# Conditioned LSTM with residual, then a shared and routed expert mixture

A Trainium2 kernel in raw Bass, and a series of changes to it. Each change is traced through the code, then its result is given.

The kernel runs an LSTM over 1024 steps, 16 tiles of `TS` = 64, starting from the hidden state `condT`. After each tile it adds the residual and applies a shared expert in eight chunks and eight gated routed experts. In the recurrence the tensor engine adds split fp16 products onto seeds that the vector engine writes into four PSUM gate banks, the scalar engine takes the tanh functions, and the Pool engine stages seeds in pieces of eight steps and forms the residual input. The first tile's input projection goes through the list `first_banks`, one product per gate block, and the vector engine copies each product into `xw`. All ordering between engines is by hand-written semaphores, among them `s_xwp0` and `s_xwc0` for that projection, `s_scale` for the weight scales, `s_staged` for the seeds and `s_link` for chains on the vector engine.

## The inputs

The reference program's inputs, by name, type and shape:

~~~text
x: float32 [2, 1024, 256]
cond_1024: float32 [2, 256]
L0_cond_Wx: float32 [256, 1024]
L0_cond_Wh: float32 [256, 1024]
L0_cond_b: float32 [1024]
L1_cond_W_router: float32 [8, 512]
L1_cond_router_bias: float32 [8]
L1_cond_s_w1: float32 [2, 512, 256]
L1_cond_s_w3: float32 [2, 512, 256]
L1_cond_s_w2: float32 [2, 256, 512]
L1_cond_r_w1: float32 [8, 256, 256]
L1_cond_r_w2: float32 [8, 256, 256]
~~~

## The kernel

This version passes the check below. Parts that the changes do not touch are left out, as marked.

~~~python
from contextlib import ExitStack
import numpy as np
import concourse.bass as bass
from concourse import mybir
ALU = mybir.AluOpType
ACT = mybir.ActivationFunctionType
F32 = mybir.dt.float32
F16 = mybir.dt.float16
U32 = mybir.dt.uint32
AX = mybir.AxisListType
P = 128
B, T, D = 2, 1024, 256
KC = D // P
H4 = 4 * D
MC = H4 // P
HC = KC * B
GATES = MC * B
G, F, O, I = range(4)
PARTS = 2
LOW_COPIES, HIGH_COPIES = 12, 7
APART = 16
EARLY = 2
BESIDE = 384
LO = 2.0 ** 12
NTOK = B * T
BANK = 512
TS = 64
TT = TS * B
NT = T // TS
HS = 8
PIECES = TS // HS
NE = 8
FSH = 1024
NQ = FSH // P
HR = 256
RC = HR // P
F_OF, G_OF, C_OF = 1, 2, 3
I_OF, O_OF = 1, 2
TF_OF, TO_OF, TC_OF = 1, 2, 3
LOGITS = 1
LT = 3
UP1 = {3 * q + 2: q for q in range(NQ)}
UP3 = {3 * q + 3: q for q in range(NQ)}
SILU = {3 * q + 3: q for q in range(NQ)}
TIMES = {3 * q + 4: q for q in range(NQ)}
DOWN_SH = {3 * q + 7 if q < NQ - 1 else 3 * q + 8: q for q in range(NQ)}
SPREAD = {26: (0, 1), 34: (2, 3), 43: (4, 5), 47: (6,), 49: (7,)}
ROUTED = (27, 30, 35, 39, 44, 48, 52, 56)
UP_R0 = {s: e for e, s in enumerate(ROUTED)}
UP_R1 = {s + 1: e for e, s in enumerate(ROUTED)}
GATE = {s + 2: e for e, s in enumerate(ROUTED)}
DOWN_R0 = {s + 2: e for e, s in enumerate(ROUTED[1:] + (ROUTED[-1] + 2,))}
DOWN_R1 = {s + 1: e for s, e in DOWN_R0.items()}
LAST = max(DOWN_R1)
MF = MC // 2
XW_FIRST = [(1, m) for m in range(MC)] + [(n, m) for n in range(2, NT) for m in range(MF)]
TERMS = ((0, 0), (0, 1), (1, 0))
PIECES_XW = [(m, c, j) for m in range(MF, MC) for c in range(KC) for j in range(len(TERMS))]
PER = KC * len(TERMS)
XW = {0: PIECES_XW[:PER], 4: PIECES_XW[PER:2 * PER]}
XW.update({5 + i: [p] for i, p in enumerate(PIECES_XW[2 * PER:])})
XW_END = {s: p[-1][0] for s, p in XW.items() if p[-1][1:] == (KC - 1, len(TERMS) - 1)}
XMAX_N = 256
NX, NW = KC * NTOK // XMAX_N, KC * H4 // XMAX_N
MAX_OF = NX + NW
TOP_ROW = MAX_OF + 2
SCALES = MAX_OF + 9
HI = {SCALES + 7 + i: i for i in range(NW)}
LO_OF = {SCALES + 8 + i: i for i in range(2 * NW)}
SPLIT_HI, SPLIT_LO = (60, 21), ((61, 63), (23, 26))
STAGE_AT = 6
WARM_UP, ROW_AT, ALL_AT = 20, 2, 3
FILL_STEP = 8
ROUTER, ROUTER_AT = 26, 4
BETWEEN = (5, 8, 11, 14)
EDGE = {0: 2, 1: 1, TS - 1: 3}
LATE_BANKS, LAG, WARM = 5, 2, 8
def router_at(s):
    return s - ROUTER_AT + sum(b < s for b in BETWEEN)
def cond_resid_kernel(nc, xT, condT, wx, wh, bT, wr, rb, sw1, sw3, sw2, rw1, rw2, eye, iota, outT):
    with ExitStack() as ctx:
        def sb(name, shape, dt=F32):
            return ctx.enter_context(nc.sbuf_tensor(name, shape, dt))
        def sem(name):
            return ctx.enter_context(nc.semaphore(name))
        def bank(name, n=1):
            return ctx.enter_context(nc.psum_tensor(name, [P, n * BANK], F32))
        gates = bank("gates", 4)
        up_sh, up_rt, acc_lg, xw_next = (bank(n) for n in ("up_sh", "up_rt", "acc_lg", "xw_next"))
        def beside(q, n, at=BESIDE):
            return gates[:, q * BANK + at:q * BANK + at + n]
# ... lines 92 to 128 left out
        ones = sb("ones", [1, P])
        wh_row, wh_top = up_rt[0:1, 0:2 * P], xw_next[:, 0:1]
        x_row, x_top = acc_lg[0:1, 0:2 * P], acc_lg[:, 2 * P:2 * P + 2]
        scale = sb("scale", [P, 4, 3])
        tops, s_wh, s_wx, s_xin = scale[:, 0, :], scale[:, 3, 0:1], scale[:, 3, 1:2], scale[:, 3, 2:3]
        sc = sb("sc", [P, 7])
        unit, two_unit, to_tanh, half_lo, s_wh_lo, wh_g, wh_g_lo = (sc[:, j:j + 1] for j in range(7))
        xw_scale = sb("xw_scale", [P, 2])
        largest = sb("largest", [P, MAX_OF])
        first_banks = (*(gates[:, q * BANK:(q + 1) * BANK] for q in (G, F)), up_sh, up_rt, xw_next, gates[:, O * BANK:(O + 1) * BANK])
        wh_times_lo = xw[:, TS * GATES:TS * GATES + KC * H4].rearrange("p (k n) -> p k n", k=KC)
        hw0 = sb("hw0", [P, GATES])
        hh = sb("hh", [P, KC, 2, B], F16)
        h_lo, h_hi = hh[:, :, 0, :], hh[:, :, 1, :]
        h32 = sb("h32", [P, 2, HS, HC])
        seeds = sb("seeds", [P, 2, HS, GATES, PARTS])
        part_fac = sb("part_fac", [P, HC, PARTS])
        addend = sb("addend", [P, HC, 3])
        c_now = sb("c_now", [P, HC])
        to = sb("to", [P, HC])
        to1 = sb("to1", [P, HC])
        tpart = sb("tpart", [P, NE])
# ... lines 151 to 166 left out
        def late(j, n=1):
            return xw[:, j * TT:(j + n) * TT]
# ... lines 169 to 190 left out
        s_up, s_up3, s_act = sem("up_for_scalar"), sem("up_w3_done"), sem("activated")
        s_hs, s_hr = sem("shared_hidden_step"), sem("routed_hidden_ready")
        s_dn = sem("mixture_summed")
        s_gb, s_second = sem("late_gates_spread"), sem("second_half_finished")
        s_fin, s_st, s_free = sem("tile_finished"), sem("tile_stored"), sem("output_buffer_free")
        def wx_slice(w, i, n):
            w = w[:].rearrange("p k g -> p (k g)")
            return w[:, i * KC * H4 // n:(i + 1) * KC * H4 // n]
        def first_slot(m):
            return first_banks[m % len(first_banks)][:, 0:TT]
        def take_back(eng, s, n):
            eng.wait_ge(s, n)
            eng.sem_inc(s, -n)
        block = ctx.enter_context(nc.Block())
        @block.sync
        def _(sp):
            sp.dma_start(wh_sb[:, 0, :], wh[:, 0, :]).then_inc(s_lw0, 16)
            for dst, src in ((wh_sb[:, 1, :], wh[:, 1, :]), (cond_sb[:], condT)):
                sp.dma_start(dst, src).then_inc(s_lw, 16)
            for dst, src in ((b_sb[:], bT), (x_sb[:, :, 0:TT], xT[:, :, 0:TT]), (wx_sb[:], wx)):
                sp.dma_start(dst, src).then_inc(s_xw0, 16)
            for dst, src in ((wr_sb[:], wr), (rb_sb[:], rb), (iota_sb[:], iota)):
                sp.dma_start(dst, src).then_inc(s_in, 16)
            sp.dma_start(x_sb[:, :, TT:NTOK], xT[:, :, TT:NTOK]).then_inc(s_x, 16)
            for dst, src in ((sw1_sb, sw1), (sw3_sb, sw3), (sw2_sb, sw2), (rw1_sb, rw1), (rw2_sb, rw2)):
                sp.dma_start(dst[:], src).then_inc(s_mw, 16)
            for n in range(NT - 1):
                sp.sem_inc(s_free, 1)
# ... lines 219 to 222 left out
            sp.wait_ge(s_fin, 1)
            sp.dma_start(outT[:, 0, (NT - 1) * TT:NTOK], osb[:, 0, :]).then_inc(s_st, 16)
            sp.wait_ge(s_st, 16 * KC)
        @block.gpsimd
        def _(pool):
            g = nc.gpsimd
            g.memset(x_sb[:, :, NTOK:NTOK + 2 * TT], 0.0).then_inc(s_added, 1)
            g.memset(xw[:, T * GATES:(T + TS) * GATES], 0.0).then_inc(s_added, 1)
            pool.wait_ge(s_added, 1)
            g.tensor_tensor(x_new[:, 0, 0:B], x_sb[:, 0, NTOK:NTOK + B], x_sb[:, 0, NTOK + B:NTOK + 2 * B], ALU.add).then_inc(s_added, 1)
            pool.wait_ge(s_xwc0, MC + 1)
            take_back(pool, s_added, 3)
            def stage(q, first):
                g.tensor_tensor(seeds[:, q % 2, :, :, 1].rearrange("p s g -> p (s g)"), xw[:, first],
                                unit.broadcast_to([P, HS * GATES]), ALU.mult).then_inc(s_staged, 1)
            def piece(q, tile):
                pool.wait_ge(s_piece, 2 * q + 1)
                first = tile * (TS * GATES) + ((q + 1) * HS + 1) * GATES
                stage(q + 1, slice(first, first + HS * GATES))
                pool.wait_ge(s_piece, 2 * q + 2)
                g.tensor_tensor(h_part[:, q % 2].rearrange("p k (s b) -> p k s b", b=B),
                                h32[:, q % 2, :, :].rearrange("p s (k b) -> p k s b", b=B),
                                half_lo.rearrange("p (k s b) -> p k s b", k=1, s=1).broadcast_to([P, KC, HS, B]),
                                ALU.mult).then_inc(s_added, 1)
                pool.wait_ge(s_added, 2 * q + 1)
                g.tensor_tensor(x_new[:, :, q * HS * B:(q + 1) * HS * B], h_part[:, q % 2],
                                x_sb[:, :, tile * TT + q * HS * B:tile * TT + (q + 1) * HS * B], ALU.add).then_inc(s_added, 1)
            def finish():
                pool.wait_ge(s_added, 2 * PIECES)
                g.tensor_copy(xt[:], x_new[:]).then_inc(s_xt, 1)
                take_back(pool, s_piece, 2 * PIECES)
                take_back(pool, s_added, 2 * PIECES)
            pool.wait_ge(s_scale, 5)
            stage(0, slice(GATES, (HS + 1) * GATES))
            for q in range(PIECES):
                piece(q, 0)
            finish()
            for it in range(1, NT - 1):
                for q in range(PIECES):
                    piece(q, it)
                finish()
            for q in range(PIECES - 1):
                piece(q, NT - 1)
        @block.scalar
        def _(act):
            activation = nc.scalar.activation
            nc.scalar.dma_start(eye_sb[:], eye).then_inc(s_eye, 16)
            nc.scalar.preload_act_table(ACT.Gelu)
            for dst, src, by in ((wh_hi[:, :, 0:D], wh_sb[:, :, 0:D], wh_g), (wh_times_lo[:, :, 0:D], wh_sb[:, :, 0:D], wh_g_lo),
                                 (wh_hi[:, :, D:H4], wh_sb[:, :, D:H4], s_wh),
                                 (wh_times_lo[:, :, D:2 * D], wh_sb[:, :, D:2 * D], s_wh_lo),
                                 (wh_small[:], wh_hi[:, :, 2 * D:H4], 1.0 / LO)):
                if by is wh_g:
                    act.wait_ge(s_scale, 2)
                if by is s_wh:
                    act.wait_ge(s_scale, 4)
                if dst.dtype is F16 and src.dtype is F16:
                    act.wait_ge(s_hi, 4)
                activation(dst, src, ACT.Identity, scale=by).then_inc(s_hi, 1)
            act.wait_ge(s_scale, 6)
            by_unit = nc.scalar.alloc_register("by_unit")
            nc.scalar.reg_load(by_unit, to_tanh[0:1, :].bitcast(U32))
            def last_of(sums):
                return sums.rearrange("p (c j) -> p c j", j=PARTS)[:, :, PARTS - 1]
            def lstm(s):
                act.wait_ge(s_sum, 3 * s + F_OF)
                activation(tf, last_of(f_sum), ACT.Tanh, scale=by_unit).then_inc(s_tanh, 1)
                act.wait_ge(s_sum, 3 * s + G_OF)
                activation(addend[:, :, 0:2], last_of(g_sum).rearrange("p (c o) -> p c o", o=1).broadcast_to([P, HC, 2]),
                           ACT.Tanh, scale=by_unit).then_inc(s_scan, 1)
                act.wait_ge(s_mulio, 2 * s + I_OF)
                activation(fac[:, :, 1], i_sum, ACT.Tanh, scale=by_unit).then_inc(s_scan, 1)
                act.wait_ge(s_mulio, 2 * s + O_OF)
                activation(to[:], o_sum, ACT.Tanh, scale=by_unit).then_inc(s_tanh, 1)
                act.wait_ge(s_sum, 3 * s + C_OF)
                activation(tc, cs[:, :, 2], ACT.Tanh, scale=0.5).then_inc(s_tanh, 1)
            def first_tile(s):
                if s < len(XW_FIRST):
                    n, m = XW_FIRST[s]
                    if s == 0:
                        act.wait_ge(s_lo, 3)
                    act.wait_ge(s_xwp, s + 1)
                    activation(xw[:, n * TS * GATES:(n + 1) * TS * GATES].rearrange("p (t g) -> p t g", g=GATES)[:, :, m * B:(m + 1) * B],
                               xw_first[s % 2].rearrange("p (t b) -> p t b", b=B), ACT.Identity,
                               bias=b_twice[:, m:m + 1] if m < KC else b_sb[:, m:m + 1], scale=2.0 if m < KC else 1.0).then_inc(s_xwe, 1)
                if s in HI:
                    if HI[s] == 0:
                        act.wait_ge(s_wxs, 1)
                    activation(wx_slice(wx_part[0], HI[s], NW), wx_slice(wx_sb, HI[s], NW), ACT.Identity, scale=s_wx).then_inc(s_hi, 1)
            def mixture(s, xw_at=None):
                if s == LT:
                    act.wait_ge(s_lc, 1)
                    activation(rt[:, 1, :], rt[:, 0, :], ACT.Tanh, scale=-1.0 / 64).then_inc(s_lt, 1)
                if s in UP1:
                    act.wait_ge(s_up, UP1[s] + 1)
                    activation(th[:], a1, ACT.Tanh, scale=0.5).then_inc(s_act, 1)
                if s in XW_END and xw_at is not None:
                    m = XW_END[s]
                    act.wait_ge(s_xwp, m - MF + 1)
                    activation(xw_at[:, :, m * B:(m + 1) * B], xw_next[:, 0:TT].rearrange("p (t b) -> p t b", b=B), ACT.Identity,
                               bias=b_sb[:, m:m + 1], scale=xw_scale[:, 0:1]).then_inc(s_xwe, 1)
                if s in UP_R1:
                    act.wait_ge(s_up, NQ + UP_R1[s] + 1)
                    activation(ge[:], up_rt[:, 0:RC * TT].rearrange("p (c t) -> p c t", c=RC), ACT.Gelu).then_inc(s_act, 1)
            def split_hi(tile):
                activation(x_part[0][:], x_sb[:, :, (tile + 2) * TT:(tile + 3) * TT], ACT.Identity, scale=s_xin).then_inc(s_parts, 1)
            for s in range(TS):
                lstm(s)
# ... lines 331 to 336 left out
            for it in range(1, NT):
# ... lines 338 to 347 left out
                take_back(act, s_lc, 1)
            act.wait_ge(s_lc, 1)
            activation(rt[:, 1, :], rt[:, 0, :], ACT.Tanh, scale=-1.0 / 64).then_inc(s_lt, 1)
            for e in range(NE):
                act.wait_ge(s_up, e + 1)
                activation(late_ge[e], late_up[e].rearrange("p (c t) -> p c t", c=RC), ACT.Gelu).then_inc(s_act, 1)
            for q in range(NQ):
                act.wait_ge(s_up, NE + q + 1)
                activation(late_th[q], late_up[NE + q][:, 0:TT], ACT.Tanh, scale=0.5).then_inc(s_act, 1)
            act.wait_ge(s_second, 1)
            nc.scalar.dma_start(outT[:, 1, (NT - 1) * TT:NTOK], osb[:, 1, :]).then_inc(s_st, 16)
        @block.vector
        def _(dve):
            v = nc.vector
            done = [0]
            def by_batch(columns):
                return columns.rearrange("p (k b) -> p k b", b=B)
            def link(ins):
                done[0] += 1
                ins.then_inc(s_link, 1)
                dve.wait_ge(s_link, done[0])
            def power(stage, at, top):
                dve.wait_ge(s_link, done[0])
                if stage == 0:
                    ins = v.tensor_scalar(scale[:, 0, at], top, 2.0 ** -40, None, ALU.max)
                if stage == 1:
                    ins = v.tensor_scalar(scale[:, 1, at].bitcast(U32), scale[:, 0, at].bitcast(U32), 0x7F800000, None, ALU.bitwise_and)
                if stage == 2:
                    ins = v.reciprocal(scale[:, 2, at], scale[:, 1, at])
                if stage == 3:
                    ins = v.tensor_scalar(scale[:, 3, at], scale[:, 2, at], 2.0 ** 13, None, ALU.mult)
                done[0] += 1
                ins.then_inc(s_link, 1)
            v.memset(x_part[1][:], 0.0).then_inc(s_warm, 1)
            link(v.memset(wx_part[1][:, 0, 0:BESIDE], 0.0))
            link(v.memset(seeds[:], 0.0))
            link(v.memset(part_fac[:, :, 0], 0.0))
            link(v.memset(part_fac[:, :, 1], 1.0 / LO))
            link(v.memset(ones[:], 1.0))
            link(v.memset(c_now[:], 0.0))
            link(v.memset(half_lo, 0.5 / LO))
            link(v.memset(hh[:], 0.0))
            dve.wait_ge(s_lw0, 16)
            v.tensor_reduce(wmax[:, 0:1], wh_sb[:, 0, :], AX.X, ALU.max, apply_absolute_value=True).then_inc(s_setup, 1)
            dve.wait_ge(s_lw, 32)
            v.tensor_reduce(wmax[:, 1:2], wh_sb[:, 1, :], AX.X, ALU.max, apply_absolute_value=True).then_inc(s_setup, 1)
            dve.wait_ge(s_row, 1)
            v.tensor_reduce(largest_of[:, 0:1], wh_row, AX.X, ALU.max).then_inc(s_one, 1)
            dve.wait_ge(s_top, 1)
            for stage in range(3):
                power(stage, slice(0, 1), wh_top)
            dve.wait_ge(s_link, done[0])
            for dst, by in ((wh_g, 2.0), (wh_g_lo, 2.0 * LO), (s_wh, 1.0), (s_wh_lo, LO), (unit, 2.0)):
                v.tensor_scalar(dst, scale[:, 2, 0:1], 2.0 ** 13 * by, None, ALU.mult).then_inc(s_scale, 1)
            link(v.tensor_scalar(two_unit, scale[:, 2, 0:1], 2.0 ** 15, None, ALU.mult))
            v.reciprocal(to_tanh, two_unit).then_inc(s_scale, 1)
            dve.wait_ge(s_xwp0, 1)
            link(v.memset(fac, 1.0))
            link(v.memset(fac[:, :, 0], 0.0))
            link(v.tensor_copy(hw0[:], acc_lg[:, 0:GATES]))
            link(v.tensor_scalar(hw0[:, 0:HC], hw0[:, 0:HC], 2.0, None, ALU.mult))
            v.tensor_copy(cexp[:].rearrange("p k (t b) -> p k t b", b=B),
                          cond_sb[:].rearrange("p (k o b) -> p k o b", k=KC, o=1).broadcast_to([P, KC, TS, B])).then_inc(s_cond, 1)
            dve.wait_ge(s_xw0, 48)
            link(v.tensor_scalar(b_twice[:], b_sb[:, 0:KC], 2.0, None, ALU.mult))
            def first_xw(m):
                dve.wait_ge(s_xwp0, m + 2)
                v.tensor_scalar(xw[:, 0:TS * GATES].rearrange("p (t g) -> p t g", g=GATES)[:, :, m * B:(m + 1) * B],
                                first_slot(m).rearrange("p (t b) -> p t b", b=B),
                                b_sb[:, m:m + 1], 2.0 if m < KC else 1.0, ALU.add, ALU.mult).then_inc(s_xwc0, 1)
            def lo_of(lo, hi, at):
                dve.wait_ge(s_hi, at)
                v.scalar_tensor_tensor(wh_lo[:, :, lo:hi], wh_hi[:, :, lo:hi], -LO, wh_times_lo[:, :, lo:hi],
                                       ALU.mult, ALU.add).then_inc(s_lo, 1)
            for m in range(MC):
                first_xw(m)
                if m == 1:
                    lo_of(0, D, 2)
                if m == 2:
                    dve.wait_ge(s_hi, 3)
                    v.scalar_tensor_tensor(wh_lo[:, :, 2 * D:H4], wh_sb[:, :, 2 * D:H4], s_wh, wh_hi[:, :, 2 * D:H4],
                                           ALU.mult, ALU.subtract).then_inc(s_lo, 1)
                if m == 5:
                    lo_of(D, 2 * D, 4)
            dve.wait_ge(s_xwc0, MC)
            v.tensor_tensor(xw[:, 0:GATES], xw[:, 0:GATES], hw0[:], ALU.add).then_inc(s_xwc0, 1)
            dve.wait_ge(s_xwc0, MC + 1)
            first_seed = gates.rearrange("p (q n) -> p q n", n=BANK)[:, :, 0:HC * PARTS].rearrange("p q (c j) -> p q c j", j=PARTS)
            v.tensor_scalar(first_seed[:, :, :, 1], xw[:, 0:GATES].rearrange("p (q c) -> p q c", c=HC), unit, None,
                            ALU.mult).then_inc(s_hhi, 1)
            v.memset(hw0[:], 0.0).then_inc(s_hlo, 1)
            dve.wait_ge(s_staged, 1)
            lg, nl, e, num, dn, sg, mask, t0, t1, t2 = (rt[:, j, :] for j in range(10))
            total, guarded, inverse, weight, share, half = (den[:, j:j + 1] for j in range(6))
            def router(n, tile, ch):
                if n == 0:
                    dve.wait_ge(s_lt, tile)
                elif n not in (1, 20, 21, 23):
                    dve.wait_ge(s_chain, ch[0])
                ch[0] += 1
                if n == 0:
                    ins = v.tensor_scalar(num, nl, 1.0, None, ALU.add)
                if n == 1:
                    ins = v.tensor_scalar(dn, nl, -1.0, 1.0, ALU.mult, ALU.add)
# ... lines 452 to 496 left out
            def mixture(s, tile, ch):
                acts, ups = (tile - 1) * (NQ + NE), (tile - 1) * NQ
                if s == LOGITS:
                    dve.wait_ge(s_lg, tile + 1)
                    ch[0] += 1
                    v.tensor_tensor(t0, logits, tpart[:], ALU.add).then_inc(s_chain, 1)
                    dve.wait_ge(s_chain, ch[0])
                    v.tensor_scalar(lg, t0, 80.0, -80.0, ALU.min, ALU.max).then_inc(s_lc, 1)
                if s in SILU:
                    q = SILU[s]
                    dve.wait_ge(s_act, acts + q + 1)
                    v.scalar_tensor_tensor(uu[:, q % 2, :], th[:], 1.0, a1, ALU.add, ALU.mult).then_inc(s_hs, 1)
                if s in TIMES:
                    q = TIMES[s]
                    dve.wait_ge(s_up3, ups + q + 1)
                    dve.wait_ge(s_hs, 2 * q + 1)
                    v.scalar_tensor_tensor(hid_sh[:, q % 2, :], uu[:, q % 2, :], 1.0 / 16, a3, ALU.mult, ALU.mult).then_inc(s_hs, 1)
                if s in GATE:
                    ex = GATE[s]
                    dve.wait_ge(s_act, acts + NQ + ex + 1)
                    v.tensor_tensor(hid_rt[:, ex % 2, :, :], ge[:], gb_ps[ex % 4].rearrange("p (c t) -> p c t", c=1).broadcast_to(
                        [P, RC, TT]), ALU.mult).then_inc(s_hr, 1)
                if s in BETWEEN:
                    router(router_at(s) + 1, tile, ch)
                for c, step in enumerate((LAST, LAST + 1)):
                    if s == step:
                        if c == 0:
                            dve.wait_ge(s_dn, tile)
                            dve.wait_ge(s_free, tile)
                        v.tensor_tensor(osb[:, c, :], acc[:, c * TT:(c + 1) * TT], xt[:, c, :], ALU.add).then_inc(s_fin, 1)
            def summed(dst, q):
                return v.tensor_tensor_scan(dst, part_fac[:].rearrange("p c j -> p (c j)"), parts[q], 0.0, ALU.mult, ALU.add)
            def lstm(s, tile, ch=None, final=False):
                piece, at = s // HS, s % HS
                n = tile * TS + s
                dve.wait_ge(s_mul, 2 * n + F_OF)
                summed(f_sum, F).then_inc(s_sum, 1)
                dve.wait_ge(s_mul, 2 * n + G_OF)
                summed(g_sum, G).then_inc(s_sum, 1)
                dve.wait_ge(s_tanh, 3 * n + TF_OF)
                v.scalar_tensor_tensor(addend[:, :, 2], tf, 1.0, c_now[:], ALU.add, ALU.mult).then_inc(s_scan, 1)
                dve.wait_ge(s_scan, 3 * n + 3)
                v.tensor_tensor_scan(cs.rearrange("p c j -> p (c j)"), fac.rearrange("p c j -> p (c j)"),
                                     addend[:].rearrange("p c j -> p (c j)"), 0.0, ALU.mult, ALU.add).then_inc(s_sum, 1)
                if final:
                    for c in range(KC):
                        v.scalar_tensor_tensor(x_new[:, c, TT - HS * B:TT - B].rearrange("p (s b) -> p s b", b=B),
                                               h32[:, piece % 2, 0:HS - 1, c * B:(c + 1) * B], half_lo,
                                               x_sb[:, c, NTOK - HS * B:NTOK - B].rearrange("p (s b) -> p s b", b=B),
                                               ALU.mult, ALU.add).then_inc(s_xt, 1)
                else:
                    v.tensor_copy(gf_seed, seeds[:, piece % 2, at, 0:O * HC, :].rearrange("p (q c) j -> p q (c j)", c=HC))
                if ch is not None and ROUTER_AT <= s < ROUTER_AT + ROUTER - len(BETWEEN):
                    router(router_at(s), tile, ch)
                dve.wait_ge(s_tanh, 3 * n + TO_OF)
                v.tensor_scalar(to1[:], to[:], 1.0, LO, ALU.add, ALU.mult).then_inc(s_own, 1)
                v.tensor_copy(parts[O], seeds[:, piece % 2, at, O * HC:I * HC, :].rearrange("p c j -> p (c j)"))
                dve.wait_ge(s_tanh, 3 * n + TC_OF)
                if not final:
                    v.scalar_tensor_tensor(h_hi, by_batch(to[:]), 1.0, by_batch(tc), ALU.add, ALU.mult).then_inc(s_hhi, 1)
                h_now = h32[:, piece % 2, at, :]
                dve.wait_ge(s_own, 2 * n + 1)
                v.tensor_tensor(h_now, to1[:], tc, ALU.mult).then_inc(s_own, 1)
                if final:
                    dve.wait_ge(s_own, 2 * n + 2)
                    v.scalar_tensor_tensor(x_new[:, :, TT - B:TT], by_batch(h_now), half_lo, x_sb[:, :, NTOK - B:NTOK],
                                           ALU.mult, ALU.add).then_inc(s_xt, 1)
                    return
                if at == HS - 1:
                    dve.wait_ge(s_staged, tile * PIECES + piece + 2)
                v.tensor_scalar(c_now[:], cs[:, :, 2], 0.5, None, ALU.mult)
                dve.wait_ge(s_own, 2 * n + 2)
                v.scalar_tensor_tensor(h_lo, h_hi, -LO, by_batch(h_now), ALU.mult, ALU.add).then_inc(s_hlo, 1)
                v.tensor_copy(parts[I], seeds[:, piece % 2, at, I * HC:GATES, :].rearrange("p c j -> p (c j)")).then_inc(s_seeded, 1)
                if at in (STAGE_AT, HS - 1):
                    dve.sem_inc(s_piece, 1)
            def first_tile(s):
                if s == 0:
                    dve.wait_ge(s_lg, 1)
                    link(v.tensor_copy(tpart[:], logits))
                    dve.wait_ge(s_x, 16)
                if s < MAX_OF:
                    k, t = divmod(s * XMAX_N, NTOK)
                    src = x_sb[:, k, t:t + XMAX_N] if s < NX else wx_slice(wx_sb, s - NX, NW)
                    v.tensor_reduce(largest[:, s:s + 1], src, AX.X, ALU.max, apply_absolute_value=True).then_inc(s_xmax, 1)
                if s == MAX_OF:
                    dve.wait_ge(s_xmax, MAX_OF)
                    v.tensor_reduce(wmax[:, 2:3], largest[:, NX:MAX_OF], AX.X, ALU.max).then_inc(s_setup, 1)
                    v.tensor_reduce(wmax[:, 3:4], largest[:, 0:NX], AX.X, ALU.max).then_inc(s_setup, 1)
                if s == TOP_ROW + 3:
                    dve.wait_ge(s_row, 2)
                    v.tensor_reduce(largest_of[:, 1:3], x_row.rearrange("p (j n) -> p j n", j=2), AX.X, ALU.max).then_inc(s_one, 1)
                if s == SCALES:
                    dve.wait_ge(s_top, 2)
                    power(0, slice(1, 3), x_top)
                if s == SCALES + 1:
                    dve.wait_ge(s_link, done[0])
                    done[0] += 1
                    v.tensor_scalar(scale[:, 0, 2:3], scale[:, 0, 2:3], 1.0, None, ALU.add).then_inc(s_link, 1)
                if SCALES + 2 <= s < SCALES + 5:
                    power(s - SCALES - 1, slice(1, 3), x_top)
                if s == SCALES + 5:
                    dve.wait_ge(s_link, done[0])
                    done[0] += 1
                    v.tensor_tensor(xw_scale[:, 1:2], s_wx, s_xin, ALU.mult).then_inc(s_link, 1)
                if s == SCALES + 6:
                    dve.wait_ge(s_link, done[0])
                    v.reciprocal(xw_scale[:, 0:1], xw_scale[:, 1:2]).then_inc(s_wxs, 1)
                if s in LO_OF:
                    i = LO_OF[s]
                    dve.wait_ge(s_hi, 5 + i // 2 + 1)
                    v.scalar_tensor_tensor(wx_slice(wx_part[1], i, 2 * NW), wx_slice(wx_sb, i, 2 * NW), s_wx,
                                           wx_slice(wx_part[0], i, 2 * NW), ALU.mult, ALU.subtract).then_inc(s_lo, 1)
            def split_lo(k, tile):
                dve.wait_ge(s_parts, tile + 1)
                ins = v.scalar_tensor_tensor(x_part[1][:, k, :], x_sb[:, k, (tile + 2) * TT:(tile + 3) * TT], s_xin,
                                             x_part[0][:, k, :], ALU.mult, ALU.subtract)
                if k == KC - 1:
                    ins.then_inc(s_xpart, 1)
# ... lines 616 to 628 left out
            def late_link(ins, wait=True):
                late_done[0] += 1
                ins.then_inc(s_chain, 1)
                if wait:
                    dve.wait_ge(s_chain, late_done[0])
            dve.wait_ge(s_lg, NT + 1)
            late_link(v.tensor_tensor(t0, logits, tpart[:], ALU.add))
            v.tensor_scalar(lg, t0, 80.0, -80.0, ALU.min, ALU.max).then_inc(s_lc, 1)
            dve.wait_ge(s_lt, NT)
            late_link(v.tensor_scalar(num, nl, 1.0, None, ALU.add), False)
            late_link(v.tensor_scalar(dn, nl, -1.0, 1.0, ALU.mult, ALU.add))
# ... lines 640 to 662 left out
            def shared(q):
                dve.wait_ge(s_act, late_acts + NE + q + 1)
                v.scalar_tensor_tensor(late_uu[q], late_th[q], 1.0, late_up[NE + q][:, 0:TT], ALU.add, ALU.mult).then_inc(s_hs, 1)
                dve.wait_ge(s_hs, 2 * q + 1)
                v.scalar_tensor_tensor(late_hs[q], late_uu[q], 1.0 / 16, late_up[NE + q][:, TT:2 * TT], ALU.mult, ALU.mult).then_inc(s_hs, 1)
            def routed(e):
                dve.wait_ge(s_gb, 1)
                v.tensor_tensor(late_hr[e], late_ge[e], late_gb[e].rearrange("p (c t) -> p c t", c=1).broadcast_to([P, RC, TT]),
                                ALU.mult).then_inc(s_hr, 1)
            for q in range(NQ):
# ... lines 673 to 676 left out
                if 1 <= q < NQ - 1:
                    routed(q - 1)
            dve.wait_ge(s_free, NT)
            dve.wait_ge(s_dn, NT)
            for c in range(KC):
                v.tensor_tensor(osb[:, c, :], acc[:, c * TT:(c + 1) * TT], x_new[:, c, :], ALU.add).then_inc((s_fin, s_second)[c], 1)
        @block.tensor
        def _(pe):
            mm = nc.tensor.matmul
            def copies(q, m, n):
                at = gates[:, q * BANK:q * BANK + n * APART].rearrange("p (r w) -> p r w", w=APART)
                return at[:, :, m * B * PARTS:(m + 1) * B * PARTS].rearrange("p r (b j) -> p r b j", j=PARTS)
# ... lines 689 to 715 left out
            def beside_up(n):
                for j in range(n):
                    mm(up_sh[:, TT:BANK], wh_hi[:, 0, j * P:(j + 1) * P], wh_hi[:, 1, 0:BANK - TT], start=True, stop=True)
            def product(ps, w, at):
                for c in range(KC):
                    last = mm(ps, w[:, c, at:at + P], xt[:, c, :], start=(c == 0), stop=(c == KC - 1))
                return last
# ... lines 723 to 727 left out
            def mixture(s, tile):
                if s == LOGITS:
                    take_back(pe, s_xt, 1)
                    for c in range(KC):
                        last = mm(logits, xt[:, c, :], wr_sb[:, c, :], start=(c == 0), stop=(c == KC - 1))
                    last.then_inc(s_lg, 1)
                if s in UP1:
                    q = UP1[s]
                    if q >= 1:
                        pe.wait_ge(s_hs, 2 * q - 1)
                    product(a1, sw1_sb, q * P).then_inc(s_up, 1)
                if s in UP3:
                    q = UP3[s]
                    if q >= 1:
                        pe.wait_ge(s_hs, 2 * q)
                    product(a3, sw3_sb, q * P).then_inc(s_up3, 1)
                if s in DOWN_SH:
                    q = DOWN_SH[s]
                    pe.wait_ge(s_hs, 2 * q + 2)
                    down(sw2_sb[:, q, :], hid_sh[:, q % 2, :], q == 0, False)
                if s in SPREAD:
                    if SPREAD[s][0] == 0:
                        take_back(pe, s_gate, 1)
                        pe.wait_ge(s_hs, 2 * NQ - 1)
                    else:
                        pe.wait_ge(s_hr, sum(at < s for at in GATE))
                    for ex in SPREAD[s]:
                        mm(gb_ps[ex % 4], gfull[:, ex:ex + 1].broadcast_to([P, P]), eye_sb[:], start=True, stop=True)
                if s in UP_R0:
                    ex = UP_R0[s]
                    if ex >= 1:
                        pe.wait_ge(s_hr, ex)
                    else:
                        pe.wait_ge(s_hs, 2 * NQ)
                    product(up_rt[:, 0:TT], rw1_sb, ex * HR)
                if s in UP_R1:
                    ex = UP_R1[s]
                    product(up_rt[:, TT:2 * TT], rw1_sb, ex * HR + P).then_inc(s_up, 1)
                for step, half_of in ((DOWN_R0, 0), (DOWN_R1, 1)):
                    if s in step:
                        ex = step[s]
                        pe.wait_ge(s_hr, ex + 1)
                        last = down(rw2_sb[:, ex * RC + half_of, :], hid_rt[:, ex % 2, half_of, :], False, s == LAST)
                        if s == LAST:
                            last.then_inc(s_dn, 1)
                if tile < NT:
                    copied = len(XW_FIRST) + (tile - 1) * (MC - MF)
                    if s == 0:
                        take_back(pe, s_xpart, 1)
                    for m, c, j in XW.get(s, []):
                        first, final = (c, j) == (0, 0), (c, j) == (KC - 1, len(TERMS) - 1)
                        if first:
                            pe.wait_ge(s_xwe, copied + m - MF)
                        of_w, of_x = TERMS[j]
                        last = mm(xw_next[:, 0:TT], wx_part[of_w][:, c, m * P:(m + 1) * P], x_part[of_x][:, c, :],
                                  start=first, stop=final)
                        if final:
                            last.then_inc(s_xwp, 1)
            pe.wait_ge(s_link, 1)
            for q in range(4):
                mm(gates[:, q * BANK:q * BANK + BESIDE], wx_part[1][:, 0, 0:P], wx_part[1][:, 0, 0:BESIDE], start=True, stop=True)
            pe.wait_ge(s_warm, 1)
            def zeros(n):
                for _ in range(n):
                    mm(up_sh[:, 0:KC * TT], x_part[1][:, 0, :], x_part[1][:].rearrange("p k t -> p (k t)"), start=True, stop=True)
            zeros(WARM_UP)
            def to_row(row, j, at):
                return mm(row[:, j * P:(j + 1) * P], wmax[:, at:at + 1], eye_sb[:], start=True, stop=True)
            def to_all(top, at, n):
                mm(top, ones[:], largest_of[:, at:at + n], start=True, stop=True).then_inc(s_top, 1)
# ... lines 798 to 806 left out
                    pe.wait_ge(s_one, 1)
                    to_all(wh_top, 0, 1)
                for c in range(KC):
                    last = mm(acc_lg[:, m * B:(m + 1) * B], wh_sb[:, c, m * P:(m + 1) * P],
                              cond_sb[:, c * B:(c + 1) * B], start=(c == 0), stop=(c == KC - 1))
            last.then_inc(s_xwp0, 1)
            pe.wait_ge(s_scale, 1)
            pe.wait_ge(s_xw0, 48)
            for m in range(MC):
                if m >= len(first_banks):
                    pe.wait_ge(s_xwc0, m - len(first_banks) + 1)
                for c in range(KC):
                    last = mm(first_slot(m), wx_sb[:, c, m * P:(m + 1) * P], x_sb[:, c, 0:TT],
                              start=(c == 0), stop=(c == KC - 1))
                last.then_inc(s_xwp0, 1)
            pe.wait_ge(s_in, 16 * 3)
            pe.wait_ge(s_cond, 1)
            for c in range(KC):
                last = mm(logits, cexp[:, c, :], wr_sb[:, KC + c, :], start=(c == 0), stop=(c == KC - 1))
            last.then_inc(s_lg, 1)
            def lstm(s, tile):
                blocks = [(m, c) for m in range(KC) for c in range(KC)]
                n = tile * TS + s
                pe.wait_ge(s_hhi, n + 1)
                low(F)
                low(G)
                one_column(O, blocks[:EARLY // 2])
                pe.wait_ge(s_hlo, n + 1)
                high(F, 1).then_inc(s_mul, 1)
                high(G, HIGH_COPIES).then_inc(s_mul, 1)
                pe.wait_ge(s_seeded, n)
                one_column(I, blocks)
                and_low(I, 1).then_inc(s_mulio, 1)
                one_column(O, blocks[EARLY // 2:])
                and_low(O, 1).then_inc(s_mulio, 1)
            def first_tile(s):
                if s < len(XW_FIRST):
                    n, m = XW_FIRST[s]
                    if s >= 2:
                        pe.wait_ge(s_xwe, s - 1)
                    for c in range(KC):
                        last = mm(xw_first[s % 2], wx_sb[:, c, m * P:(m + 1) * P], x_sb[:, c, n * TT:(n + 1) * TT],
                                  start=(c == 0), stop=(c == KC - 1))
                    last.then_inc(s_xwp, 1)
                if s == TOP_ROW:
                    pe.wait_ge(s_setup, 4)
                    to_row(x_row, 0, 2)
                if s == TOP_ROW + 1:
                    to_row(x_row, 1, 3).then_inc(s_row, 1)
                if s == TOP_ROW + 5:
                    pe.wait_ge(s_one, 2)
                    to_all(x_top, 1, 2)
            for s in range(TS):
                if s == 0:
                    pe.wait_ge(s_xwc0, 5)
                    zeros(FILL_STEP)
                    pe.wait_ge(s_hhi, 1)
                    pe.sem_inc(s_mul, 2)
                    pe.sem_inc(s_mulio, 2)
# ... lines 866 to 869 left out
                        pe.wait_ge(s_hi, 5)
                    lstm(s, 0)
                first_tile(s)
            pe.wait_ge(s_mw, 16 * 5)
            pe.wait_ge(s_lo, 3 + len(LO_OF))
            for it in range(1, NT):
                for s in range(TS):
                    lstm(s, it)
                    mixture(s, it)
                    if s in EDGE and (it, s) != (NT - 1, TS - 1):
                        beside_up(EDGE[s])
                take_back(pe, s_hs, 2 * NQ)
                take_back(pe, s_hr, NE)
            late_acts = (NT - 1) * (NQ + NE)
            beside_up(WARM)
            def late_product(ps, w, at):
                for c in range(KC):
                    last = mm(ps, w[:, c, at:at + P], x_new[:, c, :], start=(c == 0), stop=(c == KC - 1))
                return last
            def routed_up(e):
                if e >= LATE_BANKS:
# ... lines 891 to 915 left out
            for c in range(KC):
                last = mm(logits, x_new[:, c, :], wr_sb[:, c, :], start=(c == 0), stop=(c == KC - 1))
            last.then_inc(s_lg, 1)
            for e in range(NE):
                routed_up(e)
# ... lines 921 to 934 left out
def kernel(x, cond_1024, L0_cond_Wx, L0_cond_Wh, L0_cond_b, L1_cond_W_router, L1_cond_router_bias,
# ... lines 936 to 938 left out
    def rows(a):
        a = np.asarray(a)
        return np.ascontiguousarray(a.reshape(a.shape[0] // P, P, -1).transpose(1, 0, 2))
    def gate_order(a):
        i, f, o, g = np.split(np.asarray(a), 4, axis=-1)
        return np.concatenate([g, f, o, i], axis=-1)
# ... lines 945 to 962 left out
    args = [nc.dram_tensor(n, a.shape, mybir.dt.from_np(a.dtype), kind="ExternalInput").ap() for n, a in arrays.items()]
    args.append(nc.dram_tensor("outT", (P, KC, NTOK), F32, kind="ExternalOutput").ap())
# ... lines 965 to 969 left out
~~~

## The check

Each version is built for the chip and then run in the instruction-level simulator with its race detector on. The run must end, and the outputs must be finite and agree with the reference within bounds. A version can fail by a data race (a PSUM bank conflict among them), a semaphore race, a deadlock, NaN or inf, wrong values, a read of memory that it has not written, or a refusal by the build. The simulator fills memory that was never written with NaN and refuses most reads of bytes that still belong to an earlier tile.

## Change 1, to the kernel above

~~~diff
--- before.py
+++ after.py
@@ -69,8 +69,8 @@
 LO_OF = {SCALES + 8 + i: i for i in range(2 * NW)}
 SPLIT_HI, SPLIT_LO = (60, 21), ((61, 63), (23, 26))
 STAGE_AT = 6
-WARM_UP, ROW_AT, ALL_AT = 20, 2, 3
-FILL_STEP = 8
+WARM_UP, ROW_AT, ALL_AT = 28, 3, 5
+FILL_X, FILL_STEP = 8, 16
 ROUTER, ROUTER_AT = 26, 4
 BETWEEN = (5, 8, 11, 14)
 EDGE = {0: 2, 1: 1, TS - 1: 3}
@@ -135,7 +135,7 @@
         unit, two_unit, to_tanh, half_lo, s_wh_lo, wh_g, wh_g_lo = (sc[:, j:j + 1] for j in range(7))
         xw_scale = sb("xw_scale", [P, 2])
         largest = sb("largest", [P, MAX_OF])
-        first_banks = (*(gates[:, q * BANK:(q + 1) * BANK] for q in (G, F)), up_sh, up_rt, xw_next, gates[:, O * BANK:(O + 1) * BANK])
+        first_banks = (up_sh, up_rt, xw_next, gates[:, O * BANK:(O + 1) * BANK])
         wh_times_lo = xw[:, TS * GATES:TS * GATES + KC * H4].rearrange("p (k n) -> p k n", k=KC)
         hw0 = sb("hw0", [P, GATES])
         hh = sb("hh", [P, KC, 2, B], F16)
~~~

The change lengthens the warm-up and filler matmuls, moves `ROW_AT` and `ALL_AT` later, and takes gate banks `G` and `F` out of `first_banks`, leaving four. Two things are to be checked: whether each of the four banks has been read by `first_xw` before a matmul writes it again, and whether the `first_seed` columns of `gates` carry the `has_written` bits that the later accumulation needs.

`MC` is 1024 / 128 = 8, and `first_slot(m)` is bank `m % 4`, columns 0 to 127. Products 4 to 7 wait at `pe.wait_ge(s_xwc0, m - len(first_banks) + 1)` for counts 1 to 4, and each `first_xw(m)` raises `s_xwc0` once, in order, so product m + 4 follows the read of slot m. The next writer of `up_sh` is `zeros(FILL_STEP)`, behind `pe.wait_ge(s_xwc0, 5)`. Slot 4, the last one in `up_sh`, is that fifth count. The steps' matmuls reach the other three banks only after `pe.wait_ge(s_hhi, 1)`, a count that the vector engine raises after `s_xwc0` 9. The earlier reads of `wh_row` in `up_rt` and `wh_top` in `xw_next` precede the `s_scale` count awaited before product 0. Each slot is read before its bank is rewritten.

The seeds lie in the first `HC * PARTS` = 8 columns of each gate bank. The opening loop `for q in range(4):` writes columns 0 to 383 of all four banks with `start=True`, which sets those bits, and products no longer enter `G` and `F`. Bank `O` takes products 3 and 7. Each clears the bank's bits and sets columns 0 to 127, the seeds included. The Trainium skill's page "PSUM — Partial Sum Buffer" says vector writes change no bits, so `first_seed` lies on set bits in every bank.

Verdict: it passes the check.

Result: the version passed the check.

## Change 2, to the kernel above

~~~diff
--- before.py
+++ after.py
@@ -135,7 +135,7 @@
         unit, two_unit, to_tanh, half_lo, s_wh_lo, wh_g, wh_g_lo = (sc[:, j:j + 1] for j in range(7))
         xw_scale = sb("xw_scale", [P, 2])
         largest = sb("largest", [P, MAX_OF])
-        first_banks = (*(gates[:, q * BANK:(q + 1) * BANK] for q in (G, F)), up_sh, up_rt, xw_next, gates[:, O * BANK:(O + 1) * BANK])
+        first_banks = (up_sh, up_rt, xw_next, gates[:, O * BANK:(O + 1) * BANK])
         wh_times_lo = xw[:, TS * GATES:TS * GATES + KC * H4].rearrange("p (k n) -> p k n", k=KC)
         hw0 = sb("hw0", [P, GATES])
         hh = sb("hh", [P, KC, 2, B], F16)
@@ -197,7 +197,8 @@
             w = w[:].rearrange("p k g -> p (k g)")
             return w[:, i * KC * H4 // n:(i + 1) * KC * H4 // n]
         def first_slot(m):
-            return first_banks[m % len(first_banks)][:, 0:TT]
+            n = len(first_banks)
+            return first_banks[m % n][:, m // n * TT:(m // n + 1) * TT]
         def take_back(eng, s, n):
             eng.wait_ge(s, n)
             eng.sem_inc(s, -n)
@@ -367,7 +368,6 @@
                 ins.then_inc(s_link, 1)
                 dve.wait_ge(s_link, done[0])
             def power(stage, at, top):
-                dve.wait_ge(s_link, done[0])
                 if stage == 0:
                     ins = v.tensor_scalar(scale[:, 0, at], top, 2.0 ** -40, None, ALU.max)
                 if stage == 1:
@@ -376,8 +376,7 @@
                     ins = v.reciprocal(scale[:, 2, at], scale[:, 1, at])
                 if stage == 3:
                     ins = v.tensor_scalar(scale[:, 3, at], scale[:, 2, at], 2.0 ** 13, None, ALU.mult)
-                done[0] += 1
-                ins.then_inc(s_link, 1)
+                link(ins)
             v.memset(x_part[1][:], 0.0).then_inc(s_warm, 1)
             link(v.memset(wx_part[1][:, 0, 0:BESIDE], 0.0))
             link(v.memset(seeds[:], 0.0))
@@ -396,7 +395,6 @@
             dve.wait_ge(s_top, 1)
             for stage in range(3):
                 power(stage, slice(0, 1), wh_top)
-            dve.wait_ge(s_link, done[0])
             for dst, by in ((wh_g, 2.0), (wh_g_lo, 2.0 * LO), (s_wh, 1.0), (s_wh_lo, LO), (unit, 2.0)):
                 v.tensor_scalar(dst, scale[:, 2, 0:1], 2.0 ** 13 * by, None, ALU.mult).then_inc(s_scale, 1)
             link(v.tensor_scalar(two_unit, scale[:, 2, 0:1], 2.0 ** 15, None, ALU.mult))
@@ -590,17 +588,11 @@
                     dve.wait_ge(s_top, 2)
                     power(0, slice(1, 3), x_top)
                 if s == SCALES + 1:
-                    dve.wait_ge(s_link, done[0])
-                    done[0] += 1
-                    v.tensor_scalar(scale[:, 0, 2:3], scale[:, 0, 2:3], 1.0, None, ALU.add).then_inc(s_link, 1)
+                    link(v.tensor_scalar(scale[:, 0, 2:3], scale[:, 0, 2:3], 1.0, None, ALU.add))
                 if SCALES + 2 <= s < SCALES + 5:
                     power(s - SCALES - 1, slice(1, 3), x_top)
                 if s == SCALES + 5:
-                    dve.wait_ge(s_link, done[0])
-                    done[0] += 1
-                    v.tensor_tensor(xw_scale[:, 1:2], s_wx, s_xin, ALU.mult).then_inc(s_link, 1)
-                if s == SCALES + 6:
-                    dve.wait_ge(s_link, done[0])
+                    link(v.tensor_tensor(xw_scale[:, 1:2], s_wx, s_xin, ALU.mult))
                     v.reciprocal(xw_scale[:, 0:1], xw_scale[:, 1:2]).then_inc(s_wxs, 1)
                 if s in LO_OF:
                     i = LO_OF[s]
@@ -813,8 +805,6 @@
             pe.wait_ge(s_scale, 1)
             pe.wait_ge(s_xw0, 48)
             for m in range(MC):
-                if m >= len(first_banks):
-                    pe.wait_ge(s_xwc0, m - len(first_banks) + 1)
                 for c in range(KC):
                     last = mm(first_slot(m), wx_sb[:, c, m * P:(m + 1) * P], x_sb[:, c, 0:TT],
                               start=(c == 0), stop=(c == KC - 1))
@@ -876,7 +866,7 @@
                 for s in range(TS):
                     lstm(s, it)
                     mixture(s, it)
-                    if s in EDGE and (it, s) != (NT - 1, TS - 1):
+                    if s in EDGE:
                         beside_up(EDGE[s])
                 take_back(pe, s_hs, 2 * NQ)
                 take_back(pe, s_hr, NE)
~~~

The change cuts `first_banks` to four, places two column slots in each bank without the `s_xwc0` wait, waits through `link`, and runs `beside_up` on the last step too. Two things are to be checked: whether `first_xw` reads each slot undisturbed by matmuls into its bank, and whether the seed columns of gate bank `O` have their `has_written` bits set when matmuls accumulate there.

Product m now goes to bank `m % 4` at column `m // 4` times 128, so products 0 and 4 share `up_sh`, at 0:128 and 128:256. `s_xwp0` stands at 1 after the products of `cond_sb`, and product m raises it to m + 2. `first_xw(0)` starts at count 2, when only product 0 is known to be finished. On the tensor engine nothing waits inside `for m in range(MC):` any more, so the matmuls of product 4 go out behind product 3 whatever the vector engine has read. The Trainium skill's page "PSUM — Partial Sum Buffer" makes two engines in one bank and quadrant a collision even on disjoint columns. Both span 128 partitions, and no semaphore orders the read of `up_sh` against product 4.

In bank `O`, product 7 writes columns 128 to 255. Its first matmul has `start=True`, which clears the whole bank's bits, so seed columns 0 to 7 are left clear and a matmul without `start` overwrites there. That second fault concerns values after `s_hhi`. Product 4 meets the unordered read before then.

Verdict: it fails with a data race.

Result: the version failed with a data race.

~~~text
PsumBankConflict: PSUM bank conflict (core 0): DVE READ(up_sh) and the earlier PE WRITE(up_sh) both use PSUM bank 4, partitions 0-31, and nothing orders them: the earlier instruction is PE instruction #53 and engine DVE is only synchronized with PE instructions through #45. Two engines may not access one 2048-byte PSUM bank within the same 32-partition quadrant at the same time, reads included and whether or not their bytes overlap (here partitions 0-127 on PE and 0-127 on DVE): the bank is one single-ported RAM per partition and the hardware does not arbitrate. On trn2 the NEFF runs to completion and NRT reports TRAINIUM_NC_ERROR_TYPE_PSUM_COLLISION (NRT_EXEC_COMPLETED_WITH_ERR, code 1004), a colliding read can return corrupted data and a colliding Activation or DVE write is mostly dropped; measured for every pairing of a PE write, an Activation read or write and a DVE read or write in one block, clean across quadrants and across banks. Order the two with a semaphore wait, or put them on different banks. (neuron-cc's scheduler fences such pairs, in a pass concourse does not run; Tile serializes the accesses to each PSUM bank.)
[cut]
~~~

## Change 3, to the kernel above

~~~diff
--- before.py
+++ after.py
@@ -279,7 +279,7 @@
                 if dst.dtype is F16 and src.dtype is F16:
                     act.wait_ge(s_hi, 4)
                 activation(dst, src, ACT.Identity, scale=by).then_inc(s_hi, 1)
-            act.wait_ge(s_scale, 6)
+            act.wait_ge(s_scale, 5)
             by_unit = nc.scalar.alloc_register("by_unit")
             nc.scalar.reg_load(by_unit, to_tanh[0:1, :].bitcast(U32))
             def last_of(sums):
@@ -367,7 +367,6 @@
                 ins.then_inc(s_link, 1)
                 dve.wait_ge(s_link, done[0])
             def power(stage, at, top):
-                dve.wait_ge(s_link, done[0])
                 if stage == 0:
                     ins = v.tensor_scalar(scale[:, 0, at], top, 2.0 ** -40, None, ALU.max)
                 if stage == 1:
@@ -376,8 +375,7 @@
                     ins = v.reciprocal(scale[:, 2, at], scale[:, 1, at])
                 if stage == 3:
                     ins = v.tensor_scalar(scale[:, 3, at], scale[:, 2, at], 2.0 ** 13, None, ALU.mult)
-                done[0] += 1
-                ins.then_inc(s_link, 1)
+                link(ins)
             v.memset(x_part[1][:], 0.0).then_inc(s_warm, 1)
             link(v.memset(wx_part[1][:, 0, 0:BESIDE], 0.0))
             link(v.memset(seeds[:], 0.0))
@@ -394,12 +392,13 @@
             dve.wait_ge(s_row, 1)
             v.tensor_reduce(largest_of[:, 0:1], wh_row, AX.X, ALU.max).then_inc(s_one, 1)
             dve.wait_ge(s_top, 1)
-            for stage in range(3):
+            for stage in range(4):
                 power(stage, slice(0, 1), wh_top)
-            dve.wait_ge(s_link, done[0])
-            for dst, by in ((wh_g, 2.0), (wh_g_lo, 2.0 * LO), (s_wh, 1.0), (s_wh_lo, LO), (unit, 2.0)):
-                v.tensor_scalar(dst, scale[:, 2, 0:1], 2.0 ** 13 * by, None, ALU.mult).then_inc(s_scale, 1)
-            link(v.tensor_scalar(two_unit, scale[:, 2, 0:1], 2.0 ** 15, None, ALU.mult))
+            for dst, src, by in ((unit, s_wh, 2.0), (s_wh_lo, s_wh, LO), (wh_g, s_wh, 2.0)):
+                v.tensor_scalar(dst, src, by, None, ALU.mult).then_inc(s_scale, 1)
+            v.tensor_scalar(wh_g_lo, s_wh, 2.0 * LO, None, ALU.mult).then_inc(s_scale, 1)
+            dve.wait_ge(s_scale, 4)
+            link(v.tensor_scalar(two_unit, unit, 2.0, None, ALU.mult))
             v.reciprocal(to_tanh, two_unit).then_inc(s_scale, 1)
             dve.wait_ge(s_xwp0, 1)
             link(v.memset(fac, 1.0))
@@ -590,17 +589,11 @@
                     dve.wait_ge(s_top, 2)
                     power(0, slice(1, 3), x_top)
                 if s == SCALES + 1:
-                    dve.wait_ge(s_link, done[0])
-                    done[0] += 1
-                    v.tensor_scalar(scale[:, 0, 2:3], scale[:, 0, 2:3], 1.0, None, ALU.add).then_inc(s_link, 1)
+                    link(v.tensor_scalar(scale[:, 0, 2:3], scale[:, 0, 2:3], 1.0, None, ALU.add))
                 if SCALES + 2 <= s < SCALES + 5:
                     power(s - SCALES - 1, slice(1, 3), x_top)
                 if s == SCALES + 5:
-                    dve.wait_ge(s_link, done[0])
-                    done[0] += 1
-                    v.tensor_tensor(xw_scale[:, 1:2], s_wx, s_xin, ALU.mult).then_inc(s_link, 1)
-                if s == SCALES + 6:
-                    dve.wait_ge(s_link, done[0])
+                    link(v.tensor_tensor(xw_scale[:, 1:2], s_wx, s_xin, ALU.mult))
                     v.reciprocal(xw_scale[:, 0:1], xw_scale[:, 1:2]).then_inc(s_wxs, 1)
                 if s in LO_OF:
                     i = LO_OF[s]
@@ -876,7 +869,7 @@
                 for s in range(TS):
                     lstm(s, it)
                     mixture(s, it)
-                    if s in EDGE and (it, s) != (NT - 1, TS - 1):
+                    if s in EDGE:
                         beside_up(EDGE[s])
                 take_back(pe, s_hs, 2 * NQ)
                 take_back(pe, s_hr, NE)
~~~

The change derives the weight scales from `s_wh` in a new order, lowers the scalar engine's last `s_scale` wait to 5, uses `link` for scale steps, and extends `beside_up`. Two things are to be checked: whether `to_tanh` is written once `s_scale` reaches 5, and whether `wh_g` and `wh_g_lo` are written by the `s_scale` count awaited before the activations that read them.

The new loop raises `s_scale` three times, the line for `wh_g_lo` a fourth time, and the reciprocal into `to_tanh` a fifth. Before the reciprocal stand `dve.wait_ge(s_scale, 4)` and the wait inside `link` for `two_unit`, so count 5 is reached only by `to_tanh` itself. The scalar engine's `act.wait_ge(s_scale, 5)` before `reg_load` therefore covers it.

The order inside the loop is `unit`, `s_wh_lo`, `wh_g`, giving counts 1, 2 and 3, and `wh_g_lo` is count 4. The scalar engine's first activation scales by `wh_g` behind `act.wait_ge(s_scale, 2)`. Count 2 says that `unit` and `s_wh_lo` are written. The vector instruction that writes `wh_g` is the one after, and nothing makes the scalar engine wait for it, so the activation reads that column of `sc` unordered with its write.

The second activation reads `wh_g_lo`, count 4, with no wait of its own. That is a second fault of the same kind, met later because the activation for `wh_g` stands before it on the scalar engine's in-order queue.

Verdict: it fails with a data race.

Result: the version failed with a data race.

~~~text
RaceCondition: Single-core race (core 0)
READ(sc) without proper synchronization with prior op WRITE(sc) which is DVE instruction #19, but this READ is only synchronized with DVE instructions through #18.
Prior Instruction I-12289 : DVE TensorScalarPtr out=[dt.float32@sc_set+5:[[7, 128], [1, 1]]] in=[dt.float32@scale_set+9:[[12, 128], [1, 1]], 2] op0=AluOpType.mult reverse0=False op1=AluOpType.bypass reverse1=False apply_transpose=False is_tensor_scalar_addr=False is_scalar_tensor_tensor=False is_tensor_tensor_scan=False negate_second_output=False  update:S[scales_ready]++1
[cut]
~~~

## Change 4, to the kernel above

~~~diff
--- before.py
+++ after.py
@@ -590,17 +590,11 @@
                     dve.wait_ge(s_top, 2)
                     power(0, slice(1, 3), x_top)
                 if s == SCALES + 1:
-                    dve.wait_ge(s_link, done[0])
-                    done[0] += 1
-                    v.tensor_scalar(scale[:, 0, 2:3], scale[:, 0, 2:3], 1.0, None, ALU.add).then_inc(s_link, 1)
+                    link(v.tensor_scalar(scale[:, 0, 2:3], scale[:, 0, 2:3], 1.0, None, ALU.add))
                 if SCALES + 2 <= s < SCALES + 5:
                     power(s - SCALES - 1, slice(1, 3), x_top)
                 if s == SCALES + 5:
-                    dve.wait_ge(s_link, done[0])
-                    done[0] += 1
-                    v.tensor_tensor(xw_scale[:, 1:2], s_wx, s_xin, ALU.mult).then_inc(s_link, 1)
-                if s == SCALES + 6:
-                    dve.wait_ge(s_link, done[0])
+                    link(v.tensor_tensor(xw_scale[:, 1:2], s_wx, s_xin, ALU.mult))
                     v.reciprocal(xw_scale[:, 0:1], xw_scale[:, 1:2]).then_inc(s_wxs, 1)
                 if s in LO_OF:
                     i = LO_OF[s]
~~~

The change issues two steps of the scale computation through `link`, which waits after the instruction rather than before it, and moves the `xw_scale` reciprocal one step earlier. Two things are to be checked: whether the writes of `scale` by `power` have finished before the steps at `SCALES + 1` and `SCALES + 5` read them, and whether `xw_scale[:, 1:2]` is finished when the reciprocal reads it.

`SCALES` is 24 + 9 = 33. At step 33 `power(0, slice(1, 3), x_top)` writes `scale[:, 0, 1:3]`. Step 34 adds 1.0 to column 2, now with no wait in front. `first_tile(s)` is the work beside the recurrence of step `s`, as in the tensor engine's `lstm(s, 0)` and `first_tile(s)`, so one vector `lstm` stands between. It queues `to1` behind `power` and holds at `dve.wait_ge(s_own, 2 * n + 1)`, a count which that instruction completes. The Trainium skill's page "VectorE: DVE Perf Modes" finds a stale same-engine read removed by a semaphore or one intervening instruction. Here several instructions intervene, and the wait for the count of `to1`, a later instruction on the same in-order queue, stands among them. Stage 3 at step 37 and the product at step 38 are separated in the same way, and stages 1 to 3 keep their own `dve.wait_ge(s_link, done[0])`.

`link` adds one to `done`, raises `s_link` by one and waits for exactly that count. The reciprocal is the next line, so `xw_scale[:, 1:2]` is finished when it is read. It raises `s_wxs` once, at step 38, and the scalar engine waits for 1 at step 40.

Verdict: it passes the check.

Result: the version passed the check.
